# A change to a kernel

A Trainium2 kernel in raw Bass. Each change is traced through the code before it is run; then its result is given, and at the end why.

## The inputs

The reference program's inputs, by name, type and shape:

~~~text
L0_attn_x: float32 [4, 512, 256]
L0_attn_Wq_down: float32 [256, 48]
L0_attn_q_norm_w: float32 [48]
L0_attn_Wq_up: float32 [48, 2048]
L0_attn_Wq_rope: float32 [256, 1024]
L0_attn_Wkv_down: float32 [256, 64]
L0_attn_kv_norm_w: float32 [64]
L0_attn_Wk_up: float32 [64, 2048]
L0_attn_Wv_up: float32 [64, 2048]
L0_attn_Wk_rope: float32 [256, 1024]
L0_attn_Wout: float32 [2048, 256]
L0_ffn_gate_w: float32 [16, 256]
L0_ffn_W1: float32 [16, 176, 256]
L0_ffn_W2: float32 [16, 256, 176]
L0_ffn_W3: float32 [16, 176, 256]
L0_ffn_Ws1: float32 [352, 256]
L0_ffn_Ws2: float32 [256, 352]
L0_ffn_Ws3: float32 [352, 256]
L0_c: float32 [4, 256]
L0_wmod: float32 [256, 1536]
~~~

## The kernel

This version passes the check below. Parts that the changes do not touch are left out, as marked.

~~~python
# ... lines 1 to 9 stand in the diff
ACT = mybir.ActivationFunctionType
AX_X = mybir.AxisListType.X
P = 128
NB, SEQ, D = 4, 512, 256
TB = SEQ // P
NT = NB * TB
KD = D // P
H, HD, RD = 16, 128, 64
QL, KL = 48, 64
GH = 4
NG = H // GH
EPS_RMS, EPS_LN = 1e-6, 1e-5
SCALE = (HD + RD) ** -0.5
E, TOPK, EG, TOPG = 16, 4, 4, 2
FI = 176
FC = FI // 2
# ... lines 26 to 35 left out
R_FULL = R_TRI + P
R_TILE = R_FULL + NT
R_TOKEN = R_TILE + SLOT_TILES
R_ALL = R_TOKEN + NT
# ... lines 40 to 63 stand in the diff
AUX_AT = aux_plan()
AUX_LIST = [t for u in range(UNITS) for t in AUX_AT[u]]
AUX_N = len(AUX_LIST)
# ... lines 67 to 73 stand in the diff
assert PADS * ITERS == SLOT_TILES
def program(nc, x, cT, wmod, wdn, wqup, wkup, wvup, wout, wrope, rope_tab, eye, qnw_bc, kvw, kvw2, wgate, w13, w2,
            route, out):
    ctx = ExitStack()
    with ctx:
        def sb(name, shape, dt=F32):
            return ctx.enter_context(nc.sbuf_tensor(name, shape, dt))
        def sem(name):
            return ctx.enter_context(nc.semaphore(name))
        bank = [ctx.enter_context(nc.psum_tensor(f"bank{i}", [P, 512], F32)) for i in range(8)]
        score_bank, max_bank, out_bank, aux_bank = bank[0:2], bank[2:4], bank[4:6], bank[6:8]
        h_dram = nc.dram_tensor("h_dram", [NB, P, 2 * KD * SEQ], F32).ap()
        mod_dram = nc.dram_tensor("mod_dram", [NB, P, 2 * D], F32).ap()
        slots = nc.dram_tensor("slots", [SLOT_TILES * P, XW], F32).ap()
        parts = nc.dram_tensor("parts", [NT * P * TOPK, D], F32).ap()
        ck_dram = nc.dram_tensor("ck_dram", [NB, KL, 2 * SEQ], F32).ap()
        ident = sb("ident", [P, P])
        gate = sb("gate", [P, NB + 1, 2, D])
        xa = sb("xa", [P, (NB + 1) * TB, D])
        mhalf = sb("mhalf", [P, NT])
        idle = sb("idle", [P, 4])
        bst2 = sb("bst2", [P, NT, 6])
        mv2 = sb("mv2", [P, NT, 2])
        ve2 = sb("ve2", [P, NT])
        rstd2 = sb("rstd2", [P, NT])
        attention = ExitStack()
        def sb2(name, shape, dt=F32):
            return attention.enter_context(nc.sbuf_tensor(name, shape, dt))
        rope = sb2("rope", [P, TB, 2, RD])
        wr_hi = sb2("wr_hi", [P, KD, NG, 512], F32R)
        wr_lo = sb2("wr_lo", [P, KD, NG, 512], F32R)
        ab_hi = sb2("ab_hi", [P, H * QL], F32R)
        ab_lo = sb2("ab_lo", [P, H * QL], F32R)
        early = ExitStack()
        mod_o = early.enter_context(nc.sbuf_tensor("mod_o", [P, 2, 2, D], F32))
# ... lines 109 to 115 stand in the diff
        qk_tok = sb2("qk_tok", [P, 2, TB, 2, GH, P])
        o_tok = sb2("o_tok", [P, 2, TB, GH * KL])
        pad = sb2("pad", [P, XW])
# ... lines 119 to 123 left out
        wdn_s = sb1("wdn_s", [P, KD, QL + KL])
        wqup_s = sb1("wqup_s", [P, H, QL])
        wkup_s = sb1("wkup_s", [P, H, KL])
        ab_f = sb1("ab_f", [KL, H * QL])
        qnwb_s = sb1("qnwb_s", [KL, QL])
        kvw_s = sb1("kvw_s", [KL, 1])
        h_hl = sb1("h_hl", [P, 2, KD, SEQ], F32R)
        ck_hl = h_hl[0:KL].rearrange("p a k t -> p (a k t)")[:, 0:2 * SEQ].rearrange("p (a t) -> p a t", a=2)
        dn = sb1("dn", [P, NT, QL + KL])
# ... lines 133 to 142 left out
        wmod_s = sb1("wmod_s", [P, KD, 6 * D])
        csil_bc = sb1("csil_bc", [P, KD, NB, P])
        h_f = sb1("h_f", [P, KD, SEQ])
        gabs, gsgn = h_f[:, 0, :], h_f[:, 1, :]
        wvup_s = sb1("wvup_s", [P, H, KL])
        kvw2_s = sb1("kvw2_s", [P, 1])
        xn = o_tok[:].rearrange("p a q n -> p a (q n)").rearrange("p a (t d) -> p a t d", t=TB)
        dsq = mod_o[:].rearrange("p a w n -> p (a w n)")[:, 0:2 * TB * (QL + KL)].rearrange("p (t n) -> p t n", t=2 * TB)
        def h_slot(b):
            return h_st if b == 0 else h_hl
        def ck_slot(b):
            return ck_st[0:KL] if b == 0 else ck_hl
        first.close()
        t_cos = sb2("t_cos", [P, 2, 2 * GH, RD])
        t_sin = sb2("t_sin", [P, 2, 2 * GH, RD])
        qT = sb2("qT", [P, 2, 2, SEQ], F32R)
# ... lines 159 to 165 stand in the diff
        w_hi = sb("w_hi", [P, ES, KD, 2 * FI], F32R)
        loaded = ExitStack()
        w_raw = loaded.enter_context(nc.sbuf_tensor("w_raw", [P, ES, KD, 2 * FI], F32))
        loaded.close()
        w_lo = sb("w_lo", [P, ES, KD, 2 * FI], F32R)
        w2_p = sb("w2_p", [P, ES, 2, D])
        w2_s = w2_p[0:FC]
        h2T = w2_p[:, 0:4].rearrange("p e c n -> p (e c n)").rearrange("p (a k t) -> p a k t", a=2, k=KD)
        own_i = sb("own_i", [P, SLOT_TILES], I32)
        gw_s = sb("gw_s", [P, KD, E])
        tab = sb("tab", [P, R_ALL])
# ... lines 177 to 181 left out
        h2 = sb("h2", [P, NT, XW])
        ones = sb("ones", [P, P])
        sg = sb("sg", [P, NT, E])
        gm = sb("gm", [P, NT, EG])
        gsel = sb("gsel", [P, NT, EG])
# ... lines 187 to 215 left out
        sel_i = sb("sel_i", [P, CYCLE], U32)
# ... lines 217 to 223 left out
        ld_a, ld_b, ld_c, ld_d, ld_m, ld_v = (sem(n) for n in ("ld_a", "ld_b", "ld_c", "ld_d", "ld_m", "ld_v"))
        ld_x = [sem(f"ld_x{b}") for b in range(NB)]
        dve_c, pool_c = sem("dve_c"), sem("pool_c")
        c_exp, c_sil, mod_mm, mod_ev = sem("c_exp"), sem("c_sil"), sem("mod_mm"), sem("mod_ev")
        ab_mm, ab_ev = sem("ab_mm"), sem("ab_ev")
        m_mm, m_ev, g_mm, g_ev = sem("m_mm"), sem("m_ev"), sem("g_mm"), sem("g_ev")
        wr_h, wr_l, ab_h, ab_l = sem("wr_h"), sem("wr_l"), sem("ab_h"), sem("ab_l")
        zeroed = sem("zeroed")
        p_stat, p_rstd, p_xn, p_tr, p_h, p_hhi, p_hlo = (sem(n) for n in
            ("p_stat", "p_rstd", "p_xn", "p_tr", "p_h", "p_hhi", "p_hlo"))
        p_dn, p_ssq, p_rms, p_ncq, p_ctr, p_chi, p_clo, p_st, p_cst = (sem(n) for n in
            ("p_dn", "p_ssq", "p_rms", "p_ncq", "p_ctr", "p_chi", "p_clo", "p_st", "p_cst"))
        p_dnev = sem("p_dnev")
# ... lines 237 to 242 stand in the diff
        s_sin, s_rope, s_ck, s_ab, s_qk, s_ot, s_yg, s_x = (sem(n) for n in
            ("s_sin", "s_rope", "s_ck", "s_ab", "s_qk", "s_ot", "s_yg", "s_x"))
        stored, mb_mm, mb_ev, ld_f = (sem(n) for n in
            ("stored", "mb_mm", "mb_ev", "ld_f"))
        ld_w2 = sem("ld_w2")
        padded, pad_set, sent, masked, counted, listed, indexed, extended = (sem(n) for n in
            ("padded", "pad_set", "sent", "masked", "counted", "listed", "indexed", "extended"))
        z_x, z_hi, z_lo, z_h, z_sl, z_g, z_gt, z_gTc, z_y, z_zg = (sem(n) for n in
            ("z_x", "z_hi", "z_lo", "z_h", "z_sl", "z_g", "z_gt", "z_gTc", "z_y", "z_zg"))
        e_go, f_centred, f_h2p = sem("e_go"), sem("f_centred"), sem("f_h2p")
        z_now = sem("z_now")
        e_mul, e_sel, e_idx, e_yc = (sem(n) for n in ("e_mul", "e_sel", "e_idx", "e_yc"))
        ld_s = [sem(f"ld_s{j}") for j in range(CYCLE)]
        e_put = [sem(f"e_put{j}") for j in range(CYCLE)]
        ld_y = [sem(f"ld_y{j}") for j in range(4)]
        y_sum, y_gat, y_add = sem("y_sum"), sem("y_gat"), sem("y_add")
        mb_st = [sem("mb_st0"), sem("mb_st1")]
        mb_ld = [sem("mb_ld0"), sem("mb_ld1")]
        ld_ws, ld_ws2, ld_w = sem("ld_ws"), sem("ld_ws2"), sem("ld_w")
        w_h, w_l, f_stat, f_rstd, f_h2, f_tr, f_h2T, f_lg, f_sg = (sem(n) for n in
            ("w_h", "w_l", "f_stat", "f_rstd", "f_h2", "f_tr", "f_h2T", "f_lg", "f_sg"))
        e_x, e_hi, e_lo, e_h, e_sl, e_g, e_gt, e_gTc, e_y = (sem(n) for n in
# ... lines 265 to 286 left out
        AUX_K = {u: [] for u in range(UNITS)}
        for u, k, t in aux_tasks():
            AUX_K[u].append((k, t))
        def it_batch(i):
            return i // 2
# ... lines 292 to 332 left out
        def _(sp):
            sp.dma_start(cT_s[:], cT).then_inc(ld_a, 16)
            sp.dma_start(wmod_s[:, :, 0:2 * D], wmod[:, :, 0:2 * D]).then_inc(ld_a, 16)
            sp.dma_start(ident[:], eye).then_inc(ld_a, 16)
            for b in range(NB):
                sp.dma_start(xa[:, TB * (b + 1):TB * (b + 2), :],
                             x[SEQ * b:SEQ * (b + 1)].rearrange("(t p) d -> p t d", p=P)).then_inc(ld_x[b], 16)
# ... lines 340 to 360 left out
            def stage(b):
                sp.dma_start(h_st[:].bitcast(F32).rearrange("p a k t -> p (a k t)"),
                             h_dram[bass.ds(b, 1)].rearrange("b p n -> (b p) n")).then_inc(staged, 16)
                sp.dma_start(ck_st[0:KL].bitcast(F32).rearrange("p a t -> p (a t)"),
                             ck_dram[bass.ds(b, 1)].rearrange("b p n -> (b p) n")).then_inc(staged, 16)
# ... lines 366 to 438 left out
        def _(pe):
# ... lines 440 to 445 left out
            for w in range(2):
                for c in range(KD):
                    for k in range(KD):
                        mm = pe.matmul(aux_bank[0][:, (w * KD + c) * NB:(w * KD + c + 1) * NB],
                                       wmod_s[:, k, w * D + c * P:w * D + (c + 1) * P],
                                       csil[:, k, :], start=(k == 0), stop=(k == KD - 1))
            mm.then_inc(mod_mm, 1)
            def down(b):
# ... lines 454 to 456 left out
                for t in range(TB):
                    for k in range(KD):
                        mm = pe.matmul(out_bank[b % 2][:, t * P:t * P + QL + KL], h_f[:, k, t * P:(t + 1) * P],
                                       wdn_s[:, k, :], start=(k == 0), stop=(k == KD - 1))
                mm.then_inc(p_dn, 1)
            def turn_latents(b):
                pe.wait_ge(p_ncq, b // 2 + 1)
# ... lines 464 to 470 stand in the diff
                pe.wait_ge(p_xn, b + 1)
                for k in range(KD):
                    if b > 0:
                        pe.wait_ge(p_h, KD * (b - 1) + k + 1)
                    for t in range(TB):
                        mm = pe.transpose(aux_bank[k][:, t * P:(t + 1) * P], xn[:, b % 2, t, k * P:(k + 1) * P], ident[:])
                    mm.then_inc(p_tr, 1)
# ... lines 478 to 484 left out
            for h in range(H):
                mm = pe.matmul(out_bank[h // 8][0:KL, (h % 8) * QL:(h % 8 + 1) * QL], wkup_s[:, h, :],
                               wqup_s[:, h, :], start=True, stop=True)
                if h % 8 == 7:
                    mm.then_inc(ab_mm, 1)
            def row_modulations(b):
                for z, chunks in enumerate(((2, 5), (3, 4))):
                    if b > 0:
                        pe.wait_ge(mb_ev if z else g_ev, b)
                    for w in range(2):
                        for k in range(KD):
                            mm = pe.matmul(score_bank[z][:, w * D:(w + 1) * D], csil_bc[:, k, b, :],
                                           wmod_s[:, k, chunks[w] * D:(chunks[w] + 1) * D],
                                           start=(k == 0), stop=(k == KD - 1))
                    mm.then_inc(mb_mm if z else g_mm, 1)
            def aux(i, k, t):
# ... lines 501 to 507 left out
                elif i is not None:
                    kind, s = AUX_LIST[AUX_N - 2 + k]
                    assert kind in ("tq", "tk")
                    pe.wait_ge(*read_out(i, (kind, s - IT_HEADS)))
                if t[0] == "pr":
# ... lines 513 to 519 left out
                    for c in range(KD):
                        tok = slice(n * P, (n + 1) * P)
                        mm = mm3(dst[:], h_st[:, 0, c, tok], h_st[:, 1, c, tok],
# ... lines 523 to 525 left out
                elif t[0] == "ab":
                    _, par, n = t
                    g = 0 if i is None else prep_group(i, par)
                    tok = slice(n * P, (n + 1) * P)
                    mm = mm3(dst[:, 0:GH * QL], ck_st[:, 0, tok], ck_st[:, 1, tok],
                             ab_hi[:, bass.ds(g * (GH * QL), GH * QL)], ab_lo[:, bass.ds(g * (GH * QL), GH * QL)],
                             True, True)
                elif t[0] in ("tq", "tk"):
# ... lines 534 to 540 left out
                    for n in range(TB):
                        mm = pe.transpose(dst[:, n * P:(n + 1) * P], qk_tok[:, par, n, int(t[0] == "tk"), hh, :], ident[:])
                elif t[0] == "sh":
                    s = t[1]
                    pe.wait_ge(s_max, (0 if i is None else UNITS * i) + TB * (s + 1))
                    for q in range(TB):
                        at = (TB * s + q) % MAXES
                        mm = pe.transpose(dst[0:1, q * P:(q + 1) * P], nmax[:, at:at + 1], ident[:])
                elif t[0] == "ot":
                    _, par, n = t
                    pe.wait_ge(s_norm, IT_HEADS * i + (0 if par else GH) + 2)
                    for q in range(TB):
                        mm = pe.transpose(dst[:, q * P:(q + 1) * P], o_tok[:, par, q, n * P:(n + 1) * P], ident[:])
                else:
# ... lines 555 to 558 left out
                    for q in range(2):
                        for pp in range(2):
                            tok = slice((2 * n + q) * P, (2 * n + q + 1) * P)
                            mm = mm3(dst[:, q * D:(q + 1) * D], oT[:, par, pp, 0, tok], oT[:, par, pp, 1, tok],
                                     mout[:, 0, bass.ds(g2 + pp, 1), :].rearrange("p a n -> p (a n)"),
                                     mout[:, 1, bass.ds(g2 + pp, 1), :].rearrange("p a n -> p (a n)"), pp == 0, pp == 1)
                mm.then_inc(aux_done, 1)
            def score_max(i, s, q):
                k = TB * s + q
                if q == 0:
                    pe.wait_ge(s_qk, (0 if i is None else 2 * IT_HEADS * i) + 2 * (s + 1))
                if i is not None:
                    pe.wait_ge(s_max, UNITS * i + k - 1)
                elif k >= 2:
                    pe.wait_ge(s_max, k - 1)
                pe.matmul(max_bank[q % 2][:], qT[:, s % 2, 0, q * P:(q + 1) * P], kT[:, s % 2, 0, :],
                          start=True, stop=True).then_inc(s_mm, 1)
            def score(i, w):
                s, c = w // TB, w % TB
                if c == 0:
                    pe.wait_ge(s_ql, (0 if i is None else 2 * IT_HEADS * i) + 2 * (s + 1))
# ... lines 580 to 597 stand in the diff
            pe.wait_ge(ld_m, 16)
            pe.wait_ge(c_sil, 2)
            pe.wait_ge(wr_l, 1)
            pe.wait_ge(wr_h, 1)
# ... lines 602 to 604 left out
            for k, t in enumerate(AUX_FIRST):
                if t == ("tq", 0):
                    pe.wait_ge(spared, 1)
                aux(None, k, t)
                if t[0] == "ab":
# ... lines 610 to 612 left out
                if t == ("tk", 0):
                    pe.wait_ge(p_clo, NB)
                    pe.wait_ge(g_ev, NB)
# ... lines 616 to 627 stand in the diff
                    pe.wait_ge(m_ev, q - 1)
                for pr in range(2 * q, 2 * q + 2):
                    for s in range(2):
                        mm = pe.matmul(out_bank[q % 2][s * KL:(s + 1) * KL, (pr % 2) * D:(pr % 2 + 1) * D],
                                       wvup_s[:, 2 * pr + s, :], wout_s[:, 2 * pr + s, :], start=True, stop=True)
# ... lines 633 to 648 stand in the diff
            pe.wait_ge(ld_f, 32)
            def turn_inputs(n):
                pe.wait_ge(*modulated(LOGIT_ORDER[n]))
                if n >= 2:
                    pe.wait_ge(f_h2T, n - 1)
                for k in range(KD):
                    for t in range(TB):
                        mm = pe.transpose(bank[(0, 3)[n % 2] + k][:, t * P:(t + 1) * P],
                                          h2[:, LOGIT_ORDER[n] * TB + t, k * P:(k + 1) * P], ident[:])
                mm.then_inc(f_tr, 1)
            def logits(n):
# ... lines 660 to 662 left out
                for t in range(TB):
                    at = (LOGIT_ORDER[n] * TB + t) * E
                    for k in range(KD):
                        mm = pe.matmul(bank[(2, 5)[n % 2]][:, at:at + E], h2T[:, n % 2, k, t * P:(t + 1) * P],
                                       gw_s[:, k, :], start=(k == 0), stop=(k == KD - 1))
                mm.then_inc(f_lg, 1)
# ... lines 669 to 674 left out
            def inner_products(par, h_par, w_hi_e, w_lo_e):
                for k in range(KD):
                    tok = slice(k * P, (k + 1) * P)
                    mm = mm3(h_bank[h_par][:, 0:2 * FI], x_hl[:, par, 0, tok], x_hl[:, par, 1, tok],
                             w_hi_e(k), w_lo_e(k), k == 0, k == KD - 1)
                return mm
            def turn_gated(par):
                for c in range(2):
                    mm = pe.transpose(g_bank[par][0:FC, c * P:(c + 1) * P], g_s[:, par, c * FC:(c + 1) * FC], ident[:])
                return mm
            def shared_position(t, par):
# ... lines 686 to 701 left out
                def outer(c):
# ... lines 703 to 707 left out
                    for h in range(2):
                        mm = pe.matmul(y_bank[par][:, 0:D], gT[:, c, h, :], w2_s[:, E + c, h, :],
                                       start=(c == 0 and h == 0), stop=(c == 1 and h == 1))
                    if c == 1:
                        mm.then_inc(z_y, 1)
                if within(t + 2, NT):
# ... lines 714 to 716 left out
                    for k in range(KD):
                        mm = pe.transpose(x_bank[par][:, k * P:(k + 1) * P], x_now[:, k * P:(k + 1) * P], ident[:])
                    mm.then_inc(z_x, 1)
# ... lines 720 to 751 left out
            def expert_position(n, j, experts):
# ... lines 753 to 756 left out
                if within(n + 3, SLOT_TILES):
# ... lines 758 to 763 left out
                    for k in range(KD):
                        mm = pe.transpose(x_bank[jm % 2][:, k * P:(k + 1) * P], xs[:, jm, k * P:(k + 1) * P], ident[:])
                    mm.then_inc(e_x, 1)
                if within(n + 2, SLOT_TILES):
# ... lines 768 to 774 left out
                    inner_products(par, par, lambda k: w_hi[:, bass.ds(expert, 1), k, :].rearrange("p a n -> p (a n)"),
                                   lambda k: w_lo[:, bass.ds(expert, 1), k, :].rearrange("p a n -> p (a n)")).then_inc(e_h, 1)
# ... lines 777 to 784 left out
                if within(n, SLOT_TILES):
# ... lines 786 to 791 left out
                    for h in range(2):
                        mm = pe.matmul(y_bank[j % 2][:, 0:D], gT[:, j % 2, h, :],
                                       w2_s[:, bass.ds(expert, 1), h, :].rearrange("p a n -> p (a n)"),
                                       start=(h == 0), stop=(h == 1))
                    mm.then_inc(e_y, 1)
            expert_steps(pe, expert_position, expert_numbers)
        @block.vector
        def _(dve):
# ... lines 800 to 807 left out
            dve.tensor_tensor(csil[:], cT_s[:], cexp[:], ALU.mult).then_inc(c_sil, 1)
# ... lines 809 to 817 left out
            def centre(b):
# ... lines 819 to 822 left out
                for t in range(b * TB, (b + 1) * TB):
                    ins = dve.tensor_scalar(xn[:, b % 2, t % TB, :], xa[:, TB + t, :], mv[:, t, 0:1],
                                            rstd[:, b // 2, t % (2 * TB):t % (2 * TB) + 1], ALU.subtract, ALU.mult)
                ins.then_inc(p_xn, 1)
            def modulate(b):
# ... lines 828 to 831 left out
                for k in range(KD):
                    dve.wait_ge(p_tr, KD * b + k + 1)
                    dve.tensor_scalar(h_f[:, k, :], aux_bank[k][:], modT[:, 1, k, b:b + 1], modT[:, 0, k, b:b + 1],
                                      ALU.mult, ALU.add).then_inc(p_h, 1)
            def latents(b):
                dve.wait_ge(p_dn, b + 1)
                dve.tensor_copy(dn[:, b * TB:(b + 1) * TB, :],
                                out_bank[b % 2][:].rearrange("p (t n) -> p t n", t=TB)[:, :, 0:QL + KL]).then_inc(p_dnev, 1)
            def squares(half):
                t = slice(half * 2 * TB, (half + 1) * 2 * TB)
                dve.wait_ge(p_dnev, 2 * half + 2)
                chain(dve.tensor_tensor(dsq, dn[:, t, :], dn[:, t, :], ALU.mult))
                dve.tensor_reduce(ssq[:, half, 0, :], dsq[:, :, 0:QL], AX_X, ALU.add)
                dve.tensor_reduce(ssq[:, half, 1, :], dsq[:, :, QL:], AX_X, ALU.add).then_inc(p_ssq, 1)
# ... lines 846 to 852 stand in the diff
            def split_latents(b):
                dve.wait_ge(p_chi, b + 1)
                if b > 1:
                    dve.wait_ge(p_cst, 16 * (b - 1))
                dve.tensor_tensor(ck_slot(b)[:, 1, :], max_bank[b % 2][0:KL, :], ck_slot(b)[:, 0, :].bitcast(F32),
                                  ALU.subtract).then_inc(p_clo, 1)
# ... lines 859 to 886 left out
            for z in range(2):
                dve.wait_ge(ab_mm, z + 1)
                dve.scalar_tensor_tensor(
                    out=ab_f[:, z * 8 * QL:(z + 1) * 8 * QL].rearrange("p (h c) -> p h c", h=8),
                    in0=out_bank[z][0:KL, 0:8 * QL].rearrange("p (h c) -> p h c", h=8), scalar=kvw_s[:, 0:1],
                    in1=qnwb_s[:].unsqueeze(1).to_broadcast([KL, 8, QL]), op0=ALU.mult, op1=ALU.mult).then_inc(ab_ev, 1)
            dve.wait_ge(ab_h, 1)
            dve.tensor_tensor(ab_lo[0:KL], ab_f[:], ab_hi[0:KL].bitcast(F32), ALU.subtract).then_inc(ab_l, 1)
            dve.wait_ge(wr_h, 1)
            dve.tensor_tensor(wr_lo[:].rearrange("p k g n -> p (k g n)"), wr_raw,
                              wr_hi[:].bitcast(F32).rearrange("p k g n -> p (k g n)"), ALU.subtract).then_inc(wr_l, 1)
            norm_latents(1)
            split_latents(1)
            def row_modulations(b):
                g = gate[:, b + 1].rearrange("p w n -> p (w n)")
                dve.wait_ge(g_mm, b + 1)
                dve.tensor_copy(g, score_bank[0][:]).then_inc(g_ev, 1)
# ... lines 904 to 906 left out
                dve.tensor_copy(mod_o[:, b % 2, 0], score_bank[1][:, 0:D])
                dve.tensor_scalar(mod_o[:, b % 2, 1], score_bank[1][:, D:], 1.0, None, ALU.add).then_inc(mb_ev, 1)
                dve.wait_ge(g_ev, b + 1)
                dve.tensor_scalar(gsgn, g, 0.0, 0.5, ALU.is_ge, ALU.subtract)
                chain(dve.scalar_tensor_tensor(out=gabs, in0=g, scalar=-1.0, in1=g, op0=ALU.mult, op1=ALU.max))
                chain(dve.tensor_scalar(gabs, gabs, 0.25, 2.0, ALU.max, ALU.mult))
                chain(dve.tensor_tensor(g, gabs, gsgn, ALU.mult))
            def value_weights():
                for q in range(4):
                    dve.wait_ge(m_mm, q + 1)
                    pair = slice(2 * q, 2 * q + 2)
                    dve.wait_ge(m_h, q + 1)
                    dve.scalar_tensor_tensor(out=mout[:, 1, pair, :], in0=out_bank[q % 2][:].rearrange("p (a n) -> p a n", a=2),
# ... lines 920 to 926 stand in the diff
                    _, par, n = t
                    dve.wait_ge(aux_done, aux_count(i, k))
                    if not (i is None and n < 2):
                        dve.wait_ge(s_rope, pr_count(i, par, n) - 1)
                    for dst, w in ((t_cos, 0), (t_sin, 1)):
                        ins = dve.tensor_tensor(dst[:, n % 2], src[:].rearrange("p (h c) -> p h c", h=2 * GH),
                                                rope[:, n, w:w + 1].to_broadcast([P, 2 * GH, RD]), ALU.mult)
                    ins.then_inc(s_sin, 1)
                elif t[0] in ("tq", "tk"):
                    s, n = t[1], (0 if i is None else 2 * IT_HEADS * i) + 2 * t[1] + (1 if t[0] == "tq" else 2)
                    dve.wait_ge(s_qk, n)
                    hl = (qT if t[0] == "tq" else kT)[:, s % 2]
                    dve.tensor_tensor(hl[:, 1, :], src[:], hl[:, 0, :].bitcast(F32), ALU.subtract).then_inc(s_ql, 1)
                elif t[0] == "ab":
                    _, par, n = t
                    dve.wait_ge(aux_done, aux_count(i, k))
                    dve.tensor_copy(qk_tok[:, par, n, 1, :, SPARE:RD], src[:, 0:GH * QL]
                                    .rearrange("p (h c) -> p h c", h=GH)).then_inc(s_ab, 1)
                elif t[0] == "ot":
                    _, par, n = t
                    dve.wait_ge(s_ot, 4 * i + (0 if par else 2) + n + 1)
                    dve.tensor_tensor(oT[:, par, n, 1, :], src[:], oT[:, par, n, 0, :].bitcast(F32), ALU.subtract)\
                        .then_inc(s_ol, 1)
                elif t[0] == "op":
                    _, par, n = t
                    dve.wait_ge(aux_done, aux_count(i, k))
                    dve.wait_ge(s_x, 4 * i + (0 if par else 2) + n + 1)
                    dve.tensor_tensor(y_gate[:, n], src[:].rearrange("p (q n) -> p q n", q=2),
                                      gate[:, bass.ds(out_slot(i, par), 1), 0, :].to_broadcast([P, 2, D]),
                                      ALU.mult).then_inc(s_yg, 1)
            def row_max(i, s, q):
                k = TB * s + q
                dve.wait_ge(s_mm, (0 if i is None else UNITS * i) + k + 1)
                dve.tensor_reduce(nmax[:, k % MAXES:k % MAXES + 1], max_bank[q % 2][:], AX_X, ALU.max, negate=True)\
                    .then_inc(s_max, 1)
            def normalise(i, s):
                dve.wait_ge(s_pv, UNITS * i + TB * (s + 1))
                of_head = out_bank[s % 2][:, 0:TB * VW].rearrange("p (q c) -> p q c", q=TB)
                dve.reciprocal(rinv[:, s % 2, :].unsqueeze(2), of_head[:, :, KL:KL + 1]).then_inc(s_rinv, 1)
                dve.wait_ge(s_rinv, IT_HEADS * i + s + 1)
                hh = s % GH
                dve.tensor_tensor(o_tok[:, s // GH, :, hh * KL:(hh + 1) * KL], of_head[:, :, 0:KL],
                                  rinv[:, s % 2, :].unsqueeze(2).to_broadcast([P, TB, KL]), ALU.mult).then_inc(s_norm, 1)
            dve.wait_ge(p_hhi, NB)
            dve.wait_ge(p_hlo, NB)
            for k, t in enumerate(AUX_FIRST):
                aux(None, k, t)
                if t[0] == "ab":
                    row_modulations(t[2])
                    if t[2] < 2:
                        split_latents(2 + t[2])
# ... lines 978 to 985 stand in the diff
            with dve.Fori(0, ITERS) as i:
                for u in range(UNITS):
                    for s, q in maxes_at(u):
                        row_max(i, s, q)
                    for k, t in AUX_K[u]:
                        aux(i, k, t)
# ... lines 992 to 1002 left out
            for k, t in enumerate(LAST):
                aux(ITERS, k, t)
            dve.wait_ge(s_x, 4 * ITERS + 4)
            dve.wait_ge(s_norm, IT_HEADS * ITERS + 2)
# ... lines 1007 to 1021 left out
            dve.tensor_tensor(w_lo[:, E:], w_raw[:, E:], w_hi[:, E:].bitcast(F32), ALU.subtract).then_inc(w_l, 1)
# ... lines 1023 to 1125 left out
            def shared_position(t, par):
                if within(t + 2, NT):
# ... lines 1128 to 1130 left out
                    dve.tensor_tensor(x_hl[:, par, 1, :], x_bank[par][:, 0:D], x_hl[:, par, 0, :].bitcast(F32),
                                      ALU.subtract).then_inc(z_lo, 1)
                def gate_half(c):
# ... lines 1134 to 1138 left out
                    dve.tensor_tensor(g_s[:, c, :], h_bank[c][:, FI:2 * FI], sl[:, c, :], ALU.mult).then_inc(z_g, 1)
# ... lines 1140 to 1148 left out
                if within(t, NT):
# ... lines 1150 to 1152 left out
                    dve.tensor_tensor(zg, y_bank[par][:, 0:D], g2, ALU.mult).then_inc(z_zg, 1)
                    dve.wait_ge(w_h, t + 2)
                    dve.tensor_tensor(w_lo[:, bass.ds(t, 1)].rearrange("p a k n -> p (a k n)"),
                                      w_raw[:, bass.ds(t, 1)].rearrange("p a k n -> p (a k n)"),
                                      w_hi[:, bass.ds(t, 1)].bitcast(F32).rearrange("p a k n -> p (a k n)"),
                                      ALU.subtract).then_inc(w_l, 1)
# ... lines 1159 to 1162 left out
            def expert_position(n, j):
                if within(n + 3, SLOT_TILES):
                    m, jm = n + 3, (j + 3) % CYCLE
                    dve.wait_ge(ld_s[jm], 16 * (over(m, CYCLE) + 1))
                    dve.tensor_tensor(chosen_by[:, jm], xs[:, jm, X_W:].rearrange("p (a e) -> p a e", a=2),
                                      owner[:, bass.ds(m, 1), :].to_broadcast([P, 2, E]), ALU.mult).then_inc(e_mul, 1)
# ... lines 1169 to 1171 left out
                    dve.tensor_tensor(x_hl[:, jm % 2, 1, :], x_bank[jm % 2][:, 0:D], x_hl[:, jm % 2, 0, :].bitcast(F32),
                                      ALU.subtract).then_inc(e_lo, 1)
                    dve.wait_ge(e_mul, m + 1)
                    dve.tensor_reduce(sel[:, jm], chosen_by[:, jm], AX_X, ALU.add).then_inc(e_sel, 1)
                if within(n + 2, SLOT_TILES):
# ... lines 1177 to 1183 left out
                    dve.scalar_tensor_tensor(out=g_s[:, par, :], in0=h_bank[par][:, FI:2 * FI], scalar=sel[:, jm, 0:1],
                                             in1=sl[:, par, :], op0=ALU.mult, op1=ALU.mult).then_inc(e_g, 1)
# ... lines 1186 to 1195 left out
            for t in range(NT):
# ... lines 1197 to 1204 left out
                dve.tensor_tensor(ygate[:, t % 2], ysum[:, t % 2], gate[:, t // TB + 1, 1, :], ALU.mult).then_inc(y_gat, 1)
        @block.scalar
        def _(act):
            act.wait_ge(ld_a, 48)
            act.activation(cexp[:], cT_s[:], ACT.Exp, scale=-1.0).then_inc(c_exp, 1)
            def split_latents(b):
# ... lines 1211 to 1213 left out
                act.activation(ck_slot(b)[:, 0], max_bank[b % 2][0:KL, :], ACT.Copy).then_inc(p_chi, 1)
# ... lines 1215 to 1224 left out
            act.activation(ab_hi[0:KL], ab_f[:], ACT.Copy).then_inc(ab_h, 1)
# ... lines 1226 to 1229 left out
            def aux(i, k, t):
                if t[0] in ("tq", "tk"):
                    s = t[1]
                    act.wait_ge(aux_done, aux_count(i, k))
                    act.activation((qT if t[0] == "tq" else kT)[:, s % 2, 0, :], aux_home(i, k)[:], ACT.Copy).then_inc(s_qk, 1)
                elif t[0] == "sh":
                    s = t[1]
                    act.wait_ge(aux_done, aux_count(i, k))
                    act.wait_ge(s_ql, (0 if i is None else 2 * IT_HEADS * i) + 2 * s + 1)
                    act.activation(qT[0:1, s % 2, 1, :], aux_home(i, k)[0:1, :], ACT.Copy).then_inc(s_sh, 1)
                elif t[0] == "ot":
                    act.wait_ge(aux_done, aux_count(i, k))
# ... lines 1242 to 1254 stand in the diff
                act.wait_ge(m_mm, q + 1)
                act.activation(mout[:, 0, 2 * q:2 * q + 2, :], out_bank[q % 2][:].rearrange("p (a n) -> p a n", a=2),
# ... lines 1257 to 1265 stand in the diff
                b = LOGIT_ORDER[n]
                act.wait_ge(f_lg, n + 1)
                act.activation(sg[:, b * TB:(b + 1) * TB, :], bank[(2, 5)[n % 2]][:, b * TB * E:(b + 1) * TB * E]
                               .rearrange("p (t e) -> p t e", t=TB), ACT.Exp, scale=-1.0).then_inc(f_sg, 1)
# ... lines 1270 to 1284 left out
            def fetch(t):
                act.activation(x_now[:], h2[:, bass.ds(t, 1), 0:D].rearrange("p a n -> p (a n)"), ACT.Copy).then_inc(z_now, 1)
            fetch(0)
            def shared_position(t, par):
# ... lines 1289 to 1301 left out
                if within(t, NT):
                    if static(t) and t == 0:
                        act.wait_ge(ld_w, 64)
                    act.activation(w_hi[:, bass.ds(t, 1)].rearrange("p a k n -> p (a k n)"),
                                   w_raw[:, bass.ds(t, 1)].rearrange("p a k n -> p (a k n)"), ACT.Copy).then_inc(w_h, 1)
# ... lines 1307 to 1331 left out
        def _(pool):
            own = [0]
            def chain(ins):
                own[0] += 1
                ins.then_inc(pool_c, 1)
                pool.wait_ge(pool_c, own[0])
            pool.memset(xa[:, 0:TB, :], 0.0).then_inc(s_x, 1)
            pool.memset(idle[:, 0:1], 0.0).then_inc(s_x, 1)
            pool.memset(pad[:, 0:X_W], 0.0).then_inc(pad_set, 1)
            pool.memset(pad[:, X_W:X_DEST], 0.0).then_inc(pad_set, 1)
            pool.memset(pad[:, X_DEST:], float(NOWHERE)).then_inc(pad_set, 1)
            pool.memset(gate[:, 0], 0.0).then_inc(zeroed, 1)
            chain(pool.memset(mhalf[:], -0.5))
            pool.memset(ab_hi[:].bitcast(F32), 0.0)
# ... lines 1346 to 1351 left out
            def split_inputs(b):
# ... lines 1353 to 1355 left out
                pool.tensor_tensor(h_slot(b)[:, 1].rearrange("p k t -> p (k t)"), h_f[:].rearrange("p k t -> p (k t)"),
                                   h_slot(b)[:, 0].bitcast(F32).rearrange("p k t -> p (k t)"), ALU.subtract).then_inc(p_hlo, 1)
            def inverse_norms(half):
                pool.wait_ge(p_ssq, half + 1)
                pool.tensor_scalar(ve[:, half, 1, :], ssq[:, half, 0, :], 1.0 / QL, EPS_RMS, ALU.mult, ALU.add)
                chain(pool.tensor_scalar(ve[:, half, 2, :], ssq[:, half, 1, :], 1.0 / KL, EPS_RMS, ALU.mult, ALU.add))
# ... lines 1362 to 1371 left out
            def aux(i, k, t):
                if t[0] == "pr":
                    _, par, n = t
                    pool.wait_ge(s_sin, pr_count(i, par, n) + 1)
                    dst = qk_tok[:, par, n].rearrange("p a h c -> p (a h) c")
                    half = RD // 2
                    pool.tensor_tensor(dst[:, :, RD:RD + half], t_cos[:, n % 2, :, 0:half], t_sin[:, n % 2, :, half:],
                                       ALU.subtract)
                    pool.tensor_tensor(dst[:, :, RD + half:], t_cos[:, n % 2, :, half:], t_sin[:, n % 2, :, 0:half],
                                       ALU.add).then_inc(s_rope, 1)
                    tile = n if i is None else prep_batch(i, par) * TB + n
                    pool.tensor_copy(qk_tok[:, par, n, 0, :, SPARE:RD],
                                     ncq[:, bass.ds(tile, 1), :].to_broadcast([P, GH, QL])).then_inc(s_ck, 1)
                elif t[0] == "op":
                    _, par, n = t
                    c = 4 * i + (0 if par else 2) + n
                    pool.wait_ge(s_yg, c + 1)
                    pool.wait_ge(s_x, c + 2)
                    rows = xa[:, bass.ds(out_slot(i, par) * TB + 2 * n, 2), :]
                    pool.tensor_tensor(rows, rows, y_gate[:, n], ALU.add).then_inc(s_x, 1)
            def spare_rows(par):
                both = qk_tok[:, par].rearrange("p t a h c -> p (t a) h c")
                pool.memset(both[:, :, :, 0:SPARE], 0.0).then_inc(spare_c, 1)
                pool.wait_ge(spare_c, par + 1)
# ... lines 1396 to 1410 stand in the diff
                pool.wait_ge(f_stat, n + 1)
                chain(pool.tensor_scalar(ve2[:, tiles], mv2[:, tiles, 1], EPS_LN, None, ALU.add))
                pool.tensor_tensor(rstd2[:, tiles], ve2[:, tiles], mhalf[:, 0:tiles.stop - tiles.start], ALU.pow).then_inc(f_rstd, 1)
            second_deviations(0, slice(0, (NB - 1) * TB))
            for k, t in enumerate(LAST):
                aux(ITERS, k, t)
            second_deviations(1, slice((NB - 1) * TB, NT))
# ... lines 1418 to 1420 left out
            chain(pool.tensor_tensor(rows, rows, modb[:, ASIDE % 2, 1:2, :].to_broadcast([P, TB, D]), ALU.mult))
# ... lines 1422 to 1427 left out
            for t in range(NT):
                for r in range(TOPK):
                    pool.indirect_dma_start(slots, bass.IndirectOffsetOnAxis(ap=slot_i[:, t, r:r + 1], axis=0),
# ... lines 1431 to 1505 left out
~~~

## The check

Each version is built for the chip and then run in the instruction-level simulator with its race detector on. The run must end, and the outputs must be finite and agree with the reference within bounds. A version can fail by a data race, a semaphore race, a deadlock, NaN or inf, wrong values, a read of memory that it has not written, or a refusal by the build. The simulator fills memory that was never written with NaN and refuses most reads of bytes that still belong to an earlier tile.

## Change 1, to the kernel above

~~~diff
--- before.py
+++ after.py
@@ -1,9 +1,11 @@
 from contextlib import ExitStack
+import math
 import numpy as np
 import concourse.bass as bass
 from concourse import mybir
 F32 = mybir.dt.float32
 F32R = mybir.dt.float32r
+F16 = mybir.dt.float16
 I32 = mybir.dt.int32
 U32 = mybir.dt.uint32
 ALU = mybir.AluOpType
@@ -40,24 +42,25 @@
 IT_HEADS = 2 * GH
 UNITS = IT_HEADS * TB
 ITERS = NB * H // IT_HEADS
-AHEAD = 2
+AHEAD = 3
 SPARE = P - RD - QL
 VW = KL + 2
 MAXES = 2 * TB
+P_UP, V_UP = 1024.0, 1024.0
 def aux_plan():
     at = {u: [] for u in range(UNITS)}
-    for par, start in ((1, 0), (0, 16)):
+    for s in range(IT_HEADS):
+        at[TB * s].append(("sh", s + 1))
+        at[TB * s].append(("tq", s + 2))
+        at[TB * s + 1].append(("tk", s + 2))
+    for par, pr, ab in ((1, (0, 1, 3, 5), (2, 4, 6, 6)), (0, (14, 16, 18, 20), (15, 17, 19, 21))):
         for n in range(TB):
-            at[start + 2 * n].append(("pr", par, n))
-            at[start + 2 * n + 1].append(("ab", par, n))
-    for s in range(IT_HEADS):
-        at[TB * s + 1].append(("sh", s + 1))
-        at[TB * s + 1].append(("tq", s + 2))
-        at[TB * s + 2].append(("tk", s + 2))
-    for par, a, b in ((1, (10, 11), (13, 14)), (0, (20, 22), (25, 26))):
+            at[pr[n]].append(("pr", par, n))
+            at[ab[n]].append(("ab", par, n))
+    for par, a, b in ((1, (8, 9), (11, 12)), (0, (22, 23), (25, 26))):
         for n in range(2):
-            at[a[n]].insert(0, ("ot", par, n))
-            at[b[n]].insert(0, ("op", par, n))
+            at[a[n]].append(("ot", par, n))
+            at[b[n]].append(("op", par, n))
     return at
 AUX_FIRST = [("pr", 0, 0), ("ab", 0, 0), ("pr", 0, 1), ("ab", 0, 1), ("pr", 0, 2), ("ab", 0, 2),
              ("pr", 0, 3), ("ab", 0, 3), ("tq", 0), ("tk", 0), ("sh", 0), ("tq", 1), ("tk", 1)]
@@ -67,7 +70,9 @@
 assert AUX_N % 2 == 0
 def maxes_at(u):
     s = u // TB
-    return {0: ((s + 1, 2), (s + 1, 3)), 3: ((s + 2, 0), (s + 2, 1))}.get(u % TB, ())
+    return {2: ((s + 2, 0), (s + 2, 1)), 3: ((s + 2, 2), (s + 2, 3))}.get(u % TB, ())
+def before_score(t):
+    return t[0] in ("sh", "tk")
 ASIDE = 1
 LOGIT_ORDER = [b for b in range(NB) if b != ASIDE] + [ASIDE]
 PADS = SLOT_TILES // ITERS
@@ -109,7 +114,8 @@
         early.close()
         mout = sb2("mout", [P, 2, H // 2, D], F32R)
         modT = sb2("modT", [P, 2, KD, NB])
-        ckv = sb2("ckv", [P, NT, VW])
+        ckv = sb2("ckv", [P, NT, KL])
+        vals = sb2("vals", [P, NT, 2, VW], F16)
         ncq = sb2("ncq", [P, NT, QL])
         h_st = sb2("h_st", [P, 2, KD, SEQ], F32R)
         ck_st = sb2("ck_st", [P, 2, SEQ], F32R)
@@ -159,7 +165,10 @@
         kT = sb2("kT", [P, 2, 2, SEQ], F32R)
         nmax = sb2("nmax", [P, MAXES])
         rinv = sb2("rinv", [P, 2, TB])
-        probT = sb2("probT", [P, TB, SEQ])
+        p_f = sb2("p_f", [P, 2, SEQ])
+        p_hi = sb2("p_hi", [P, TB, SEQ], F16)
+        p_lo = sb2("p_lo", [P, TB, SEQ], F16)
+        log_up = sb2("log_up", [P, 1])
         oT = sb2("oT", [P, 2, 2, 2, SEQ], F32R)
         y_gate = sb2("y_gate", [P, 2, 2, D])
         attention.close()
@@ -237,6 +246,7 @@
         staged, p_st0 = sem("staged"), sem("p_st0")
         s_score, s_max, s_exp, s_mm, s_sh, s_pv, s_norm, s_rinv = (sem(n) for n in
             ("s_score", "s_max", "s_exp", "s_mm", "s_sh", "s_pv", "s_norm", "s_rinv"))
+        s_pl, v_h, v_l, log_set = (sem(n) for n in ("s_pl", "v_h", "v_l", "log_set"))
         spared, spare_c = sem("spared"), sem("spare_c")
         aux_done = sem("aux_done")
         s_ql, s_ol, m_h = sem("s_ql"), sem("s_ol"), sem("m_h")
@@ -464,7 +474,7 @@
                 if b >= 2:
                     pe.wait_ge(p_clo, b - 1)
                 for t in range(TB):
-                    mm = pe.transpose(max_bank[b % 2][0:KL, t * P:(t + 1) * P], ckv[:, b * TB + t, 0:KL], ident[:])
+                    mm = pe.transpose(max_bank[b % 2][0:KL, t * P:(t + 1) * P], ckv[:, b * TB + t, :], ident[:])
                 mm.then_inc(p_ctr, 1)
             pe.wait_ge(mod_ev, 1)
             for b in range(NB):
@@ -580,18 +590,23 @@
                     pe.wait_ge(s_sh, (0 if i is None else IT_HEADS * i) + s + 1)
                 if i is not None:
                     pe.wait_ge(s_exp, UNITS * i + w - 1)
+                elif w >= 2:
+                    pe.wait_ge(s_exp, w - 1)
                 tok = slice(c * P, (c + 1) * P)
                 mm3(score_bank[w % 2][:], kT[:, s % 2, 0, tok], kT[:, s % 2, 1, tok], qT[:, s % 2, 0, :], qT[:, s % 2, 1, :],
                     True, True).then_inc(s_score, 1)
             def weigh_values(i, u):
                 s, c = u // TB, u % TB
-                pe.wait_ge(s_exp, UNITS * i + u + 1)
+                pe.wait_ge(s_pl, UNITS * i + u + 1)
                 if c == 0:
                     pe.wait_ge(s_norm, IT_HEADS * i + s + 1)
                 for q in range(TB):
-                    mm = pe.matmul(out_bank[s % 2][:, q * VW:(q + 1) * VW], probT[:, c, q * P:(q + 1) * P],
-                                   ckv[:, bass.ds(it_batch(i) * TB + c, 1), :].rearrange("p a n -> p (a n)"),
-                                   start=(c == 0 and q == 0), stop=(c == TB - 1 and q == TB - 1), skip_group_check=True)
+                    tok = slice(q * P, (q + 1) * P)
+                    for n, (p, a) in enumerate(((p_hi, 0), (p_lo, 0), (p_hi, 1))):
+                        mm = pe.matmul(out_bank[s % 2][:, q * VW:(q + 1) * VW], p[:, c, tok],
+                                       vals[:, bass.ds(it_batch(i) * TB + c, 1), a, :].rearrange("p t n -> p (t n)"),
+                                       start=(c == 0 and q == 0 and n == 0), stop=(c == TB - 1 and q == TB - 1 and n == 2),
+                                       skip_group_check=True)
                 mm.then_inc(s_pv, 1)
             pe.wait_ge(ab_ev, 2)
             pe.wait_ge(p_clo, 1)
@@ -616,12 +631,11 @@
                     pe.wait_ge(mb_ev, NB)
                     for q in range(TB):
                         score_max(None, 0, q)
-                if t == ("tq", 1):
-                    score(None, 0)
-                if t == ("tk", 1):
-                    score_max(None, 1, 0)
-                    score(None, 1)
-                    score_max(None, 1, 1)
+            score(None, 0)
+            for w in (1, 2):
+                score_max(None, 1, 2 * w - 2)
+                score_max(None, 1, 2 * w - 1)
+                score(None, w)
             pe.wait_ge(ld_v, 48)
             for q in range(4):
                 if q >= 2:
@@ -633,16 +647,19 @@
                 mm.then_inc(m_mm, 1)
             pe.wait_ge(m_ev, 4)
             pe.wait_ge(spared, 2)
+            pe.wait_ge(v_l, 1)
             with pe.Fori(0, ITERS) as i:
                 for u in range(UNITS):
                     weigh_values(i, u)
-                    for s, q in maxes_at(u)[:1]:
-                        score_max(i, s, q)
-                    score(i, u + AHEAD)
-                    for s, q in maxes_at(u)[1:]:
+                    for s, q in maxes_at(u):
                         score_max(i, s, q)
                     for k, t in AUX_K[u]:
-                        aux(i, k, t)
+                        if before_score(t):
+                            aux(i, k, t)
+                    score(i, u + AHEAD)
+                    for k, t in AUX_K[u]:
+                        if not before_score(t):
+                            aux(i, k, t)
             for k, t in enumerate(LAST):
                 aux(ITERS, k, t)
             pe.wait_ge(s_x, 4 * ITERS + 4)
@@ -846,7 +863,7 @@
             def norm_latents(half):
                 t = slice(half * 2 * TB, (half + 1) * 2 * TB)
                 dve.wait_ge(p_rms, half + 1)
-                dve.tensor_tensor(ckv[:, t, 0:KL], dn[:, t, QL:],
+                dve.tensor_tensor(ckv[:, t, :], dn[:, t, QL:],
                                   rms[:, half, 1, :].unsqueeze(2).to_broadcast([P, 2 * TB, KL]), ALU.mult)
                 dve.tensor_tensor(ncq[:, t, :], dn[:, t, 0:QL],
                                   rms[:, half, 0, :].unsqueeze(2).to_broadcast([P, 2 * TB, QL]), ALU.mult).then_inc(p_ncq, 1)
@@ -920,7 +937,8 @@
                                              scalar=kvw2_s[:, 0:1], in1=mout[:, 0, pair, :].bitcast(F32),
                                              op0=ALU.mult, op1=ALU.subtract).then_inc(m_ev, 1)
             dve.memset(o_tok[:, 1], 0.0).then_inc(s_norm, 1)
-            dve.memset(ckv[:, :, KL:], 1.0).then_inc(s_norm, 1)
+            dve.memset(vals[:, :, 0, KL:], V_UP)
+            dve.memset(vals[:, :, 1, KL:], 0.0).then_inc(s_norm, 1)
             def aux(i, k, t):
                 src = aux_home(i, k)
                 if t[0] == "pr":
@@ -978,8 +996,12 @@
                 if t == ("tk", 0):
                     for q in range(TB):
                         row_max(None, 0, q)
-            for q in range(2):
+            for q in range(TB):
                 row_max(None, 1, q)
+            dve.tensor_scalar(vals[:, :, 0, 0:KL], ckv[:], V_UP, None, ALU.mult).then_inc(v_h, 1)
+            dve.wait_ge(v_h, 1)
+            dve.scalar_tensor_tensor(out=vals[:, :, 1, 0:KL], in0=ckv[:], scalar=V_UP, in1=vals[:, :, 0, 0:KL],
+                                     op0=ALU.mult, op1=ALU.subtract).then_inc(v_l, 1)
             for q in mb_st:
                 dve.wait_ge(q, 32)
             value_weights()
@@ -1242,13 +1264,19 @@
                     act.activation(oT[:, t[1], t[2], 0, :], aux_home(i, k)[:], ACT.Copy).then_inc(s_ot, 1)
             def exponentials(i, u):
                 act.wait_ge(s_score, (0 if i is None else UNITS * i) + u + 1)
-                act.activation(probT[:, u % TB, :], score_bank[u % 2][:], ACT.Exp, scale=SCALE).then_inc(s_exp, 1)
+                act.activation(p_hi[:, u % TB, :], score_bank[u % 2][:], ACT.Exp, bias=log_up[:, 0:1], scale=SCALE)
+                if i is not None:
+                    act.wait_ge(s_pl, UNITS * i + u - 1)
+                elif u >= 2:
+                    act.wait_ge(s_pl, u - 1)
+                act.activation(p_f[:, u % 2, :], score_bank[u % 2][:], ACT.Exp, bias=log_up[:, 0:1], scale=SCALE)\
+                    .then_inc(s_exp, 1)
             act.wait_ge(p_cst, 16 * (NB - 1))
             for k, t in enumerate(AUX_FIRST):
                 aux(None, k, t)
-                if t == ("tq", 1):
-                    exponentials(None, 0)
-            exponentials(None, 1)
+            act.wait_ge(log_set, 1)
+            for u in range(AHEAD):
+                exponentials(None, u)
             for q in mb_st:
                 act.wait_ge(q, 32)
             for q in range(4):
@@ -1257,9 +1285,13 @@
                                ACT.Copy, scale=kvw2_s[:, 0:1]).then_inc(m_h, 1)
             with act.Fori(0, ITERS) as i:
                 for u in range(UNITS):
+                    for k, t in AUX_K[u]:
+                        if before_score(t):
+                            aux(i, k, t)
                     exponentials(i, u + AHEAD)
                     for k, t in AUX_K[u]:
-                        aux(i, k, t)
+                        if not before_score(t):
+                            aux(i, k, t)
             for k, t in enumerate(LAST):
                 aux(ITERS, k, t)
             def gate_exponentials(n):
@@ -1396,15 +1428,22 @@
                 for n in range(TB):
                     ins = pool.memset(qk_tok[:, par, n, 1, :, 0:1], 1.0)
                 ins.then_inc(spared, 1)
+            def low_probs(i, u):
+                pool.wait_ge(s_exp, (0 if i is None else UNITS * i) + u + 1)
+                pool.tensor_tensor(p_lo[:, u % TB, :], p_f[:, u % 2, :], p_hi[:, u % TB, :], ALU.subtract).then_inc(s_pl, 1)
             pool.wait_ge(wr_h, 1)
             pool.wait_ge(wr_l, 1)
             spare_rows(0)
             for k, t in enumerate(AUX_FIRST):
                 aux(None, k, t)
+            pool.memset(log_up[:], math.log(P_UP)).then_inc(log_set, 1)
+            for u in range(AHEAD):
+                low_probs(None, u)
             pool.wait_ge(m_mm, 4)
             spare_rows(1)
             with pool.Fori(0, ITERS) as i:
                 for u in range(UNITS):
+                    low_probs(i, u + AHEAD)
                     for k, t in AUX_K[u]:
                         aux(i, k, t)
             def second_deviations(n, tiles):
~~~

### Trace

1. The hunks in order.
- Imports `math`, adds `F16`.
- `AHEAD` 2 to 3, `P_UP`, `V_UP`; new `aux_plan`, `maxes_at`, `before_score`.
- `ckv` loses its ones columns; `vals` [P,16,2,66] F16 is added.
- `probT` gives way to `p_f` (2 slots F32), `p_hi`, `p_lo` (4 slots F16) and `log_up` [P,1].
- Semaphores `s_pl`, `v_h`, `v_l`, `log_set`.
- PE: latent transpose index, `score` wait in the prologue, `weigh_values` as three F16 products, prologue order, `v_l` wait, loop order.
- DVE: `norm_latents`, memsets of `vals`, four `row_max` for head 1, building of `vals`.
- ACT: two exponentials per unit, prologue of three, aux tasks split around them.
- Pool: `low_probs`, `memset(log_up)`, loop order.

2. Aux order. Each unit's list starts with "sh" or "tk", because the `s` loop appends first: unit 0 = sh1, tq2, pr; unit 1 = tk2, pr. PE and ACT therefore still run in list order when they split by `before_score`. Head 4 is transposed at units 8 and 9, and its ab tasks end at unit 6. Head 8 is at units 24 and 25, and its ab tasks end at 21. Closed.

3. Could the maxima come too late? `sh`(s+1) at unit 4s waits `s_max` for 4(s+2): 8 at s=0, and the prologue makes k=0..7. At s=1 it needs 12, from units 2 and 3. `score_max` at unit 4s+2 needs `s_qk` of tk(s+2), issued at 4s+1. No cycle.

4. Slots of q and k. tq(s+2) overwrites `qT[s%2]` on ACT after `exponentials(i, u + AHEAD)` with w=4s+3, which waited on the last score of head s. tk follows in the next unit. Score w=4s+4 at unit 4s+1 follows PE's sh at unit 4s. Ordered.

5. Probability slots. `p_hi` slot w%4 was last read by PE and Pool for w-4. Score w is issued at unit w-3, after `weigh_values(w-3)`; the Trainium skill says matmuls complete in program order, so `s_score` covers PE's read. `weigh_values(w-4)` waited `s_pl` >= w-3, which covers Pool's. `p_lo` follows through `s_exp`. `p_f` slot w%2 needs low_probs(w-2), whose count is w-1: exactly `act.wait_ge(s_pl, UNITS * i + u - 1)`. Bank `w % 2` needs exp(w-2), and `s_exp` sits on the second activation.

6. Prologue. PE score(2) waits `s_exp` 1; ACT waits `log_set`; Pool sets it after its prologue aux tasks. ACT exp(2) needs `s_pl` 1, from low_probs(0). Loop unit 0 needs `s_pl` 1 and makes score 3 on `s_exp` 2. No cycle.

7. Values. The scaled latent is at most 8·1024 = 8192 after RMS normalisation, and a probability is about 1024, both inside F16. The ones columns are 1024 and 0, so both scalings cancel in the quotient. Start is true only at c=q=n=0; later columns find clear bits and overwrite. The `vals` memsets and `v_l` are on DVE, and `pe.wait_ge(v_l, 1)` covers them. `ckv` of both halves reaches DVE's second read through `p_ncq`, PE, ACT and `p_chi`.

8. Space, in bytes. Persistent: 31952. `rope`, `wr_*`, `ab_*`: 40960, giving 72912. `mout` 16384, `modT` 64, `ckv` 4096, `vals` 4224, `ncq` 3072, `h_st` 8192, `ck_st` 4096, `qk_tok` 32768, `o_tok` 8192: 154000. `pad` 288 words (taking `XW` as 256+32) is 1152: 155152. Then `t_cos`, `t_sin` 8192, `qT`, `kT` 16384, `nmax`, `rinv` 64, `p_*` 12288, `log_up` 4, `oT` 16384, `y_gate` 4096: 212564. The limit of about 208 KiB is 212992. It fits narrowly, if the omitted lines 119 to 123 add only the `first` stack and views.

9. The second stack reuses the space of `first`. Offsets from its base, alignment padding left aside: `wdn_s` to 896, `wqup_s` to 3968, `wkup_s` to 8064, `ab_f` to 11136, `qnwb_s` and `kvw_s` to about 11332, `h_hl` to 19524, `dn` to 26692, then X bytes of omitted lines 133 to 142, then `wmod_s` of 12288. New side: `kT` ends at 24576, `rinv` at 24640, `p_f` at 28736, `p_hi` at 32832, `p_lo` at 36928, `log_up` at 36928. The remaining first-stack tensors total about 12.3 KB, so X is at most roughly 6.5 KB, and `log_up` lies inside `wmod_s` at about 10236 - X.

10. Who still reads `wmod_s` then? `row_modulations(b)` on PE, after the ab tasks, reads chunks 2 to 5 of both k. `p_f`, `p_hi` and `p_lo` are safe: their first writes follow `score(None, 0)`, which is behind those matmuls in PE's queue. `log_up` has no such wait. Pool's last condition is `pool.wait_ge(s_sin, pr_count(...) + 1)` for ("pr",0,3). DVE gives it after its row modulations 0, 1, 2, but before ab 3 and row modulation 3. The next Pool lines are the rope work and `pool.memset(log_up[:], math.log(P_UP))`.

11. Does anything else order it? PE's `row_modulations(3)` waits for `g_ev` and `mb_ev` of 3 and raises `g_mm`, `mb_mm`, which Pool does not wait for before the memset. `log_set` orders only the ACT reader after the memset.

12. Are those exact bytes read? k stride is 6144 and a chunk is 1024. X holds small statistics (`bst`, `mv`, `ve`, `rstd`, `ssq`, `rms`, `cT_s`, `cexp`, `csil`), about 1.1 KB if shaped like their named uses. 10236 - 1120 = 9116, which is k=1, byte 2972: chunk 2, read for z=0. X from 0 to about 2044 puts `log_up` in chunk 2 or 3; from 2045 to 4092 in chunks 0 and 1, which only the early modulation reads. X is left out, so the overlap is likely, not certain.

13. Remaining places. `oT` and `y_gate` are first written inside the loop, after PE's value weights. The trailing Pool `low_probs` precede the `LAST` additions in Pool's order. Loads over the attention space and the staging waits are in lines left out.

14. Weighing. Counts, slots, scaling and banks close. The space sum closes narrowly. The one open access is Pool's early `memset(log_up)` over old `wmod_s` bytes, with no wait behind `row_modulations(3)`. The forecast is a data race between Pool's write and PE's read, dependent on the omitted small tensors.

Verdict before the run: it fails with a data race (chance of passing: 42 in 100).

### Result

The version failed with a data race.

~~~text
RaceCondition: Single-core race (core 0)
WRITE(log_up) without proper synchronization with prior op READ(wmod_s) which is PE instruction #166, but this WRITE is only synchronized with PE instructions through #161.
Prior Instruction I-503 :  PE Matmult out=[dt.float32@bank0_set:[[512, 128], [1, 256]]] in=[dt.float32@wmod_s_set+2048:[[3072, 128], [1, 256]], dt.float32@csil_bc_set+896:[[1024, 128], [1, 128]]] start_tensor_calc=False stop_tensor_calc=True tile_size=(128, 128) tile_position=(0, 0) 
Current Instruction I-5327 :  PL Memset out=[dt.float32@log_up_set:[[1, 128], [1, 1]]] mode=Const constant=1088278174  update:S[log_set]++1
~~~

## Trying a fix

Step 10 found it. Matmul I-503, PE #166, is `row_modulations(3)`: `wmod_s_set+2048` is 1536 + 512, k=1 of chunk 2; `csil_bc_set+896` is k=1, b=3. Pool's I-5327 `log_up` memset reaches only #161. It needs a wait behind that last modulation, which raises `mb_mm`.

~~~diff
--- before.py
+++ after.py
@@ -1437,4 +1437,5 @@
             for k, t in enumerate(AUX_FIRST):
                 aux(None, k, t)
+            pool.wait_ge(mb_mm, NB)
             pool.memset(log_up[:], math.log(P_UP)).then_inc(log_set, 1)
             for u in range(AHEAD):
~~~

The fourth `mb_mm` increment sits on the last matmul of `row_modulations(3)`, after every `wmod_s` read in PE's queue. Those matmuls need DVE's evacuations, SP's DMAs, and ACT and Pool work already issued, while `log_set` holds only ACT's later exponentials and what follows them, so no cycle appears. No space or count changes. The remaining risk is a second fault hidden behind this one, likely in overlays or waits resting on left-out lines. Chance of passing: 75 in 100.

The patched version passed the check.

The run confirms that Pool's memset was the one unordered access in the check; the patched version was not run on a chip. The patch cures the fault. It gives up only the memset's freedom to run beside the row modulations, since ACT's and Pool's next work there already waits for `score(None, 0)`, which PE issues behind them. PE's call with b=3 stands in left-out lines, but the message shows it.

## Why change 1 failed

The rule, shown by the message: a write into reused bytes must be ordered behind every earlier access to those bytes, here the old tensor's last read of them. Before the change these bytes fell to `oT`, by the trace's offsets, and `oT` is first written inside the loop, behind PE's modulations.

A chip can be harmed. The Trainium skill's overview says engines run independently and synchronise only through semaphores, so ln 1024 could replace a modulation weight before PE reads it. Whether it does depends on timing.

The trace in hindsight. Steps 9 to 12 decided it: the offset 36928 - 26692 = 10236 less the omitted bytes, the missing wait, and the read of k=1, chunk 2 in `row_modulations(3)`.

Step 2 is false in "Each unit's list starts with "sh" or "tk"": unit 2 holds only ("ab", 1, 0) and unit 3 only ("pr", 1, 2). The order argument survives, since wherever "sh" or "tk" occurs it stands first in its unit's list.

Steps 8, 9 and 12 rested on left-out lines and on guessed sizes for `XW` and the small statistics. The result settles the overlap. The read chunk spans bytes 8192 to 9215 of `wmod_s`, so by step 9's offsets the omitted part is 1024 to 2044 bytes, and the guess of about 1120 fits. The build also accepted the narrow space total, and the patched version leaves it unchanged.

To carry over. When a tensor is added to a stack that reuses the space of closed tensors, work out which old tensors lie under it and check that its first write is ordered, directly or through other waits, behind their last accesses to those bytes; an increment that only announces the new value does not give this order.
